# A change to a kernel

A Trainium2 kernel in raw Bass. Each change is traced through the code before it is run; then its result is given, and at the end why.

## The inputs

The reference program's inputs, by name, type and shape:

~~~text
x: float32 [64, 64, 512]
itok_B_0_7: int32 [64]
L0_cond_Wg: float32 [512, 2048]
L0_cond_Wu: float32 [512, 2048]
L0_cond_Wd: float32 [2048, 512]
L0_cond_Ag: float32 [8, 512, 16]
L0_cond_Bg: float32 [8, 16, 2048]
L0_cond_Au: float32 [8, 512, 16]
L0_cond_Bu: float32 [8, 16, 2048]
L0_cond_Ad: float32 [8, 2048, 16]
L0_cond_Bd: float32 [8, 16, 512]
L1_cond_weights: float32 [8, 64, 64]
~~~

## The kernel

This version passes the check below. Parts that the changes do not touch are left out, as marked.

~~~python
from contextlib import ExitStack
import concourse.bass as bass
from concourse import mybir
F32 = mybir.dt.float32
F32R = mybir.dt.float32r
I32 = mybir.dt.int32
ALU = mybir.AluOpType
ACT = mybir.ActivationFunctionType
P = 128
BATCH, SEQ, D, I = 64, 64, 512, 2048
ADAPTERS, RANK = 8, 16
CH = I // P
KT = D // P
GROUPS, GT, HALF = 4, 1024, 512
STEPS = GROUPS * CH
SLOTS = GT // SEQ
QUADS, QS = 4, 4
QT, QR = QS * SEQ, QS * RANK
BLK = 2 * HALF
WB = 2 * P
PIECE = 2
PIECES = CH // PIECE
BC = 2 * WB
GATHER = SLOTS * 2 * 16
PAIRS, PT = 16, 256
BAT = 4
BATS = CH // BAT
HD = D // 2
TR = 2 * RANK
ADA_LO, ADA_HI, HI0, ADB_HI, ADB_LO, HI1, LO0, LO1, WDC = 0, 32, 64, 320, 352, 384, 640, 896, 1152
B11, B12, B21, B22, T1, T2, T3, NT4 = range(8)
A11, A12, A22, S1, S2, S3, S4 = range(7)
XOPS = (B11, T1, T2, B21, T3, B22, NT4)
KIB4 = 4096
def cond_resid_kernel(nc, x, xg, idx, packed, wd, a_gu, b_gu, a_d, b_d, w1, slot_mask, tok_mask, eye, out):
    ctx = ExitStack()
    with ctx:
        def sem(name):
            return ctx.enter_context(nc.semaphore(name))
        slab = ctx.enter_context(nc.sbuf_tensor("slab", [P, 53208], F32))
        base = nc.sbuf_base - 53208 * 4
        def at(name, offset, shape, dt=F32):
            return nc.alloc_sbuf_tensor_at(name, shape, dt, offset=base + offset)
        xst = [at(f"xst{k}", k * KIB4, [P, BLK]) for k in range(8)]
# ... lines 45 to 55 left out
        bq = [at(f"bq{i}", 147456 + i * 16384, [P, QUADS, PIECE, BC], F32R) for i in range(2)]
        t_st = [[at(f"t_st{u}{i}", 180224 + i * 8192 + u * KIB4, [P, GT], F32R) for i in range(2)] for u in range(2)]
        a_all = at("a_all", 196608, [P, ADAPTERS, KT * 2, RANK])
        aq = at("aq", 200704, [P, KT * 2, QS, RANK])
        t_f = at("t_f", 202752, [P, QT])
        b_raw = at("b_raw", 204800, [P, PIECE, WB])
        b_hl = at("b_hl", 206848, [P, PIECE, BC], F32R)
# ... lines 63 to 87 left out
        ps = [ctx.enter_context(nc.psum_tensor(f"ps{i}", [P, 2 * D], F32)) for i in range(4)]
        RA = [ps[0][:, 0:D], ps[2][:, 0:D]]
        RB = [ps[0][:, D:2 * D], ps[2][:, D:2 * D]]
        RC = [ps[1][:, 0:D], ps[3][:, 0:D]]
        RD = ps[3][:, D:2 * D]
        RT = ps[1][:, D:2 * D]
        T_BANKS = [RT, RA[1], RB[1], RC[1]]
        h_dram = nc.dram_tensor("h_dram", (PAIRS, P, CH, PT), F32, kind="Internal").ap()
        b_dram = nc.dram_tensor("b_dram", (PIECES, ADAPTERS, RANK, PIECE * BC), F32, kind="Internal").ap()
        idx_in, a_in, const_in = sem("idx_in"), sem("a_in"), sem("const_in")
        x_in = [sem(f"x_in{k}") for k in range(4)]
        w_in = [sem(f"w_in{i}") for i in range(2)]
        b_in, b_stored = sem("b_in"), sem("b_stored")
        bq_in = [sem(f"bq_in{i}") for i in range(4)]
        h_stored = [sem(f"h_stored{i}") for i in range(2)]
        x_added, x_hi_done, x_lo_done = sem("x_added"), sem("x_hi_done"), sem("x_lo_done")
        w_added, w_hi_done, w_lo_done = sem("w_added"), sem("w_hi_done"), sem("w_lo_done")
        b_hi_done, b_lo_done = sem("b_hi_done"), sem("b_lo_done")
        a_gathered, t_done, t_masked = sem("a_gathered"), sem("t_done"), sem("t_masked")
        t_hi_done, t_lo_done = sem("t_hi_done"), sem("t_lo_done")
        p1_done, p2_done, p3_done, p4_done = sem("p1_done"), sem("p2_done"), sem("p3_done"), sem("p4_done")
        p5_done, p6_done, p7_done, l22_done = sem("p5_done"), sem("p6_done"), sem("p7_done"), sem("l22_done")
        p1_kept, p5_kept, u2_kept = sem("p1_kept"), sem("p5_kept"), sem("u2_kept")
        c11_done, u3_done, v22_done, c12_done = sem("c11_done"), sem("u3_done"), sem("v22_done"), sem("c12_done")
# ... lines 112 to 132 left out
        y_last_stored = sem("y_last_stored")
        def number(eng, b):
            return eng.value_load(idx_i[0:1, b:b + 1], min_val=0, max_val=ADAPTERS - 1)
        block = ctx.enter_context(nc.Block())
        @block.sync
        def _(sp):
            def load_w(s):
                if s >= 2:
                    sp.wait_ge(w_lo_done, 3 * (s - 2) + 1)
                sp.dma_start(raw[s % 2][:, :], packed[s % CH]).then_inc(w_in[s % 2], 16)
            def load_x(g):
                sp.wait_ge(x_lo_done, 7 * g)
                for k in range(4):
                    sp.dma_start(xst[k][:, :], xg[g, :, k]).then_inc(x_in[k], 16)
            def store_h(s):
                g, c = divmod(s, CH)
                sp.wait_ge(h1_done, s + 1)
                sp.wait_ge(h2_done, s + 1)
                sp.dma_start(h_dram[4 * g:4 * g + 4, :, c, :].rearrange("q p t -> p q t"),
                             h_f[s % 2][:, :].rearrange("p (q t) -> p q t", q=4)).then_inc(h_stored[s % 2], 16)
            def store_b(k):
                sp.wait_ge(b_lo_done, k + 1)
                sp.dma_start(b_dram[k].rearrange("a r c -> (a r) c"),
                             b_hl[:, :, :].bitcast(F32).rearrange("p k c -> p (k c)")).then_inc(b_stored, 16)
            slot_numbers = {}
            def gather_b(n, first, last):
                g, k = divmod(n, PIECES)
                if k == first == 0:
                    for b in range(SLOTS):
                        slot_numbers[b] = number(sp, g * SLOTS + b)
                sp.wait_ge(b_stored, 16 * (k + 1 if g == 0 else PIECES))
                if n >= 2:
                    sp.wait_ge(p4_done, 2 * n - 2)
                for b in range(first, last):
                    a = slot_numbers[b]
                    for half in range(2):
                        r = half * QR + (b % QS) * RANK
                        sp.dma_start(bq[n % 2][r:r + RANK, b // QS, :, :].bitcast(F32).rearrange("r k c -> r (k c)"),
                                     b_dram[k, bass.ds(a, 1)].rearrange("a r c -> (a r) c"))\
                            .then_inc(bq_in[n % 4], 16)
            def load_wd(c):
                if c == 0:
                    sp.wait_ge(p4_done, STEPS - CH)
                if c >= 4:
                    sp.wait_ge(wd_lo_done, c - 3)
                sp.dma_start(wd_raw[c % 4][:, :], wd[c]).then_inc(wd_in[c % 4], 16)
# ... lines 179 to 197 left out
            def load_bd(p):
# ... lines 199 to 202 left out
                for b in range(QS):
                    a = number(sp, p * QS + b)
                    for rep in range(3):
                        r = rep * TR + (b % 2) * RANK
                        sp.dma_start(bd_raw[p % 2][r:r + RANK, b // 2, :],
                                     b_d[bass.ds(a, 1)].rearrange("a r d -> (a r) d")).then_inc(bd_in[p % 2], 16)
            load_w(0)
            sp.dma_start(xst[B11][:, :], xg[0, :, B11]).then_inc(x_in[B11], 16)
            sp.dma_start(xst[B22][:, :], xg[0, :, B22]).then_inc(x_in[B22], 16)
            load_w(1)
            sp.wait_ge(idx_in, 16)
            store_b(0)
            gather_b(0, 0, SLOTS)
            for s in range(STEPS):
                if s + 2 < STEPS:
                    load_w(s + 2)
                if 0 < s < PIECES:
                    store_b(s)
                if s == 1:
                    gather_b(1, 0, SLOTS)
                if s >= 2 and s // 2 + 1 < GROUPS * PIECES:
                    at = s % 2 * (SLOTS // 2)
                    gather_b(s // 2 + 1, at, at + SLOTS // 2)
                if s >= 1:
                    store_h(s - 1)
                if s % CH == 2 and s // CH + 1 < GROUPS:
                    load_x(s // CH + 1)
                if s == STEPS - CH + 4:
# ... lines 231 to 255 left out
        @block.gpsimd
        def _(pool):
            def gather_a(g, q):
                if g + q:
                    pool.wait_ge(t_done, g * QUADS + q)
                for s in range(QS):
                    a = number(pool, g * SLOTS + q * QS + s)
                    pool.tensor_copy(aq[:, :, s, :], a_all[:, bass.ds(a, 1), :, :].rearrange("p a k r -> p (a k) r"))\
                        .then_inc(a_gathered, 1)
            def load_b(k):
                pool.wait_ge(b_lo_done, k)
                pool.dma_start(b_raw[:, :, :], b_gu[k]).then_inc(b_in, 16)
            def load_res(p):
                if p == 0:
                    pool.wait_ge(h1_done, STEPS)
                    pool.wait_ge(h2_done, STEPS)
                if p >= 2:
                    pool.wait_ge(y_done, 2 * (p - 1))
                pool.dma_start(xs[p % 2][:, :, :], x[p]).then_inc(res_in[p % 2], 16)
            def load_mix(p):
                if p >= 2:
                    pool.wait_ge(mix_lo_done, p - 1)
                for b in range(QS):
                    a = number(pool, p * QS + b)
                    r = SEQ * (b % 2)
                    pool.dma_start(mix[p % 2][r:r + SEQ, b // 2, r:r + SEQ],
                                   w1[bass.ds(a, 1)].rearrange("a c d -> (a c) d")).then_inc(mix_in[p % 2], 16)
            def store_y(p):
                for j in range(2):
                    pool.wait_ge(y_done, 2 * p + j + 1)
                    pool.dma_start(out[p, :, j], ys[p % 2][:, j, :]).then_inc(y_stored[p % 2], 16)
            pool.dma_start(b_raw[:, :, :], b_gu[0]).then_inc(b_in, 16)
            pool.wait_ge(idx_in, 16)
            pool.wait_ge(a_in, 16)
            for q in range(QUADS):
                gather_a(0, q)
            load_b(1)
            gather_a(1, 0)
            for k in range(2, 6):
                load_b(k)
            gather_a(1, 1)
            load_b(6)
            gather_a(1, 2)
            load_b(7)
            gather_a(1, 3)
            for g in range(2, GROUPS):
                for q in range(QUADS):
                    gather_a(g, q)
            load_res(0)
            for i in range(2):
                pool.wait_ge(h_stored[0], 16 * STEPS // 2)
                pool.memset(mix[i][:, :, :], 0.0).then_inc(mix_zero, 1)
            pool.wait_ge(mix_zero, 2)
            load_mix(0)
            for p in range(1, PAIRS):
                load_res(p)
                load_mix(p)
                store_y(p - 1)
            for i in range(2):
                pool.wait_ge(y_stored[i], 32 * ((PAIRS - i) // 2))
        @block.scalar
        def _(act):
            act.dma_start(idx_i[0:1, :], idx).then_inc(idx_in, 16)
            act.dma_start(xst[B12][:, :], xg[0, :, B12]).then_inc(x_in[B12], 16)
            act.dma_start(a_all[:, :, :, :], a_gu).then_inc(a_in, 16)
            act.dma_start(xst[B21][:, :], xg[0, :, B21]).then_inc(x_in[B21], 16)
            act.dma_start(smask[:, :], slot_mask).then_inc(const_in, 16)
            act.dma_start(tmask[:, :], tok_mask).then_inc(const_in, 16)
            act.dma_start(eye_f[:, :], eye).then_inc(const_in, 16)
            def hi(dst, src):
                return act.activation(dst, src, ACT.Copy)
            def x_hi(g, k):
                src = XOPS[k]
                if src < 4:
                    act.wait_ge(x_in[src], 16 * (g + 1))
                else:
                    act.wait_ge(x_added, 4 * g + (T3, T1, T2, NT4).index(src) + 1)
                if g:
                    freed = (p1_done, p5_done, p6_done, p2_done, p7_done, p3_done, p4_done)[k]
                    act.wait_ge(freed, CH * g)
                hi(xo_hi[k][:, :], xst[src][:, :]).then_inc(x_hi_done, 1)
            def w_hi_raw(s):
                act.wait_ge(w_in[s % 2], 16 * (s // 2 + 1))
                if s >= 2:
                    act.wait_ge(p4_done, s - 1)
                hi(w_hi[s % 2][:, 0:3 * WB], raw[s % 2][:, 0:3 * WB]).then_inc(w_hi_done, 1)
            def w_hi_sum(s, half):
                act.wait_ge(w_added, 4 * s + 3 + half)
                a = half * 2 * WB
                hi(w_hi[s % 2][:, 3 * WB + a:5 * WB + a], wsum[:, a:a + 2 * WB]).then_inc(w_hi_done, 1)
            def b_hi(k):
                act.wait_ge(b_in, 16 * (k + 1))
                if k:
                    act.wait_ge(b_stored, 16 * k)
                hi(b_hl[:, :, 0:WB], b_raw[:, :, :]).then_inc(b_hi_done, 1)
            def t_hi(g, q):
                i = g * QUADS + q
                act.wait_ge(t_masked, i + 1)
                cols = slice(q * QT, (q + 1) * QT)
                hi(t_st[0][g % 2][0:QR, cols], t_f[0:QR, :]).then_inc(t_hi_done, 1)
                hi(t_st[1][g % 2][QR:P, cols], t_f[QR:P, :]).then_inc(t_hi_done, 1)
            def keep_p1(s):
                act.wait_ge(p1_done, s + 1)
                if s:
                    act.wait_ge(h1_done, s)
                act.activation(p1_s[:, :], RA[s % 2], ACT.Copy).then_inc(p1_kept, 1)
            def keep_p5(s):
                act.wait_ge(p5_done, s + 1)
                if s:
                    act.wait_ge(u3_done, s)
                act.activation(p5_s[:, :], RC[s % 2], ACT.Copy).then_inc(p5_kept, 1)
            def keep_u2(s):
                act.wait_ge(p6_done, s + 1)
                if s:
                    act.wait_ge(h2_done, s)
                act.activation(u2_s[:, :], RA[s % 2], ACT.Copy).then_inc(u2_kept, 1)
            def silu_1(s):
                act.wait_ge(c11_done, s + 1)
                act.activation(p1_s[:, :], p1_s[:, :], ACT.Silu).then_inc(silu1_done, 1)
            def silu_2(s):
                act.wait_ge(c12_done, s + 1)
                act.activation(u2_s[:, :], u2_s[:, :], ACT.Silu).then_inc(silu2_done, 1)
# ... lines 378 to 441 left out
            def mix_split_hi(p):
                act.wait_ge(mix_in[p % 2], 16 * QS * (p // 2 + 1))
                if p >= 2:
                    act.wait_ge(mixed, 2 * (p - 1))
                hi(mix_hi[p % 2][:, :, :], mix[p % 2][:, :, :]).then_inc(mix_hi_done, 1)
            def x1_split_hi(p, j):
                act.wait_ge(x1_done, 2 * p + j + 1)
                if p:
                    act.wait_ge(mixed, 2 * (p - 1) + j + 1)
                hi(x1_hi[:, j, :], xs[p % 2][:, j, :]).then_inc(x1_hi_done, 1)
            x_hi(0, 0)
            w_hi_raw(0)
            w_hi_sum(0, 0)
            x_hi(0, 1)
            x_hi(0, 2)
            b_hi(0)
            keep_p1(0)
            w_hi_sum(0, 1)
            for q in range(QUADS):
                t_hi(0, q)
                x_hi(0, 3 + q)
            act.wait_ge(const_in, 48)
            hi(eye_r[:, :], eye_f[:, :])
            for s in range(STEPS):
                g, c = divmod(s, CH)
                more = s + 1 < STEPS
                first, last = c == 0 and g > 0, c == CH - 1 and g + 1 < GROUPS
                if more:
                    w_hi_raw(s + 1)
                if s:
                    keep_p1(s)
                if first:
                    x_hi(g, 4)
                keep_p5(s)
# ... lines 476 to 534 left out
        def _(dve):
            def lo(dst, src, hi):
                return dve.tensor_tensor(dst, src, hi.bitcast(F32), ALU.subtract)
            def x_add(g, k, half):
                dst, a, b, op = ((T3, B22, B12, ALU.subtract), (T1, B12, B11, ALU.subtract),
                                 (T2, B22, T1, ALU.subtract), (NT4, B21, T2, ALU.subtract))[k]
                for src in (a, b):
                    if src < 4:
                        dve.wait_ge(x_in[src], 16 * (g + 1))
                    else:
                        dve.wait_ge(x_added, 4 * g + k)
                cols = slice(0, BLK) if half is None else slice(half * HALF, (half + 1) * HALF)
                m = dve.tensor_tensor(xst[dst][:, cols], xst[a][:, cols], xst[b][:, cols], op)
                if half != 0:
                    m.then_inc(x_added, 1)
            def x_lo(g, k):
                dve.wait_ge(x_hi_done, 7 * g + k + 1)
                lo(xo_lo[k][:, :], xst[XOPS[k]][:, :], xo_hi[k][:, :]).then_inc(x_lo_done, 1)
            def w_add(s, k):
                r = raw[s % 2]
                c = [r[:, i * WB:(i + 1) * WB] for i in range(4)]
                w = [wsum[:, i * WB:(i + 1) * WB] for i in range(4)]
                if k == 0:
                    dve.wait_ge(w_in[s % 2], 16 * (s // 2 + 1))
                    if s:
                        dve.wait_ge(w_hi_done, 3 * s)
                    dve.tensor_tensor(w[0], c[3], c[2], ALU.add).then_inc(w_added, 1)
                if k == 1:
                    dve.tensor_tensor(w[2], c[0], c[3], ALU.subtract).then_inc(w_added, 1)
                if k == 2:
                    dve.wait_ge(w_added, 4 * s + 1)
                    dve.tensor_tensor(w[1], w[0], c[0], ALU.subtract).then_inc(w_added, 1)
                if k == 3:
                    dve.wait_ge(w_added, 4 * s + 3)
                    dve.tensor_tensor(w[3], c[1], w[1], ALU.subtract).then_inc(w_added, 1)
            def w_lo_raw(s):
                dve.wait_ge(w_hi_done, 3 * s + 1)
                lo(w_lo[s % 2][:, 0:3 * WB], raw[s % 2][:, 0:3 * WB], w_hi[s % 2][:, 0:3 * WB]).then_inc(w_lo_done, 1)
            def w_lo_sum(s, half):
                dve.wait_ge(w_hi_done, 3 * s + 2 + half)
                a, b = half * 2 * WB, 3 * WB + half * 2 * WB
                lo(w_lo[s % 2][:, b:b + 2 * WB], wsum[:, a:a + 2 * WB], w_hi[s % 2][:, b:b + 2 * WB])\
                    .then_inc(w_lo_done, 1)
            def b_lo(k):
                dve.wait_ge(b_hi_done, k + 1)
                lo(b_hl[:, :, WB:2 * WB], b_raw[:, :, :], b_hl[:, :, 0:WB]).then_inc(b_lo_done, 1)
            def t_mask(g, q):
                i = g * QUADS + q
                dve.wait_ge(t_done, i + 1)
                if i:
                    dve.wait_ge(t_lo_done, 2 * i)
                bank = T_BANKS[q] if g == 0 else RT
                dve.tensor_tensor(t_f[:, :].rearrange("p (b t) -> p b t", t=SEQ),
                                  bank[:, 0:QT].rearrange("p (b t) -> p b t", t=SEQ),
                                  smask[:, :].unsqueeze(2).to_broadcast([P, QS, SEQ]), ALU.mult).then_inc(t_masked, 1)
            def t_lo(g, q):
                i = g * QUADS + q
                cols = slice(q * QT, (q + 1) * QT)
                gate, up = t_st[0][g % 2], t_st[1][g % 2]
                dve.wait_ge(t_hi_done, 2 * i + 1)
                lo(gate[QR:P, cols], t_f[0:QR, :], gate[0:QR, cols]).then_inc(t_lo_done, 1)
                dve.wait_ge(t_hi_done, 2 * i + 2)
                lo(up[0:QR, cols], t_f[QR:P, :], up[QR:P, cols]).then_inc(t_lo_done, 1)
            def make_c11(s):
                dve.wait_ge(p2_done, s + 1)
                dve.wait_ge(p1_kept, s + 1)
                dve.tensor_tensor(p1_s[:, :], RB[s % 2], p1_s[:, :], ALU.add).then_inc(c11_done, 1)
            def make_u3(s):
                dve.wait_ge(p7_done, s + 1)
                dve.wait_ge(p5_kept, s + 1)
                if s:
                    dve.wait_ge(h2_done, s)
                dve.tensor_tensor(v22[:, :], RA[s % 2], p5_s[:, :], ALU.add).then_inc(u3_done, 1)
            def make_c22(s):
                dve.wait_ge(l22_done, s + 1)
                dve.wait_ge(u3_done, s + 1)
                dve.tensor_tensor(v22[:, :], RD, v22[:, :], ALU.add).then_inc(v22_done, 1)
            def make_c12(s):
                dve.wait_ge(p3_done, s + 1)
                dve.wait_ge(u2_kept, s + 1)
                dve.tensor_tensor(u2_s[:, :], RC[s % 2], u2_s[:, :], ALU.add).then_inc(c12_done, 1)
            def make_h2(s):
                if s >= 2:
                    dve.wait_ge(h_stored[s % 2], 16 * (s // 2))
                dve.wait_ge(silu2_done, s + 1)
                dve.wait_ge(v22_done, s + 1)
                dve.tensor_tensor(h_f[s % 2][:, HALF:GT], u2_s[:, :], v22[:, :], ALU.mult).then_inc(h2_done, 1)
            def make_h1(s):
                dve.wait_ge(silu1_done, s + 1)
                dve.wait_ge(p4_done, s + 1)
                dve.tensor_tensor(h_f[s % 2][:, 0:HALF], RA[s % 2], p1_s[:, :], ALU.mult).then_inc(h1_done, 1)
            def wd_lo(c):
# ... lines 627 to 672 left out
            def mix_split_lo(p):
                dve.wait_ge(mix_hi_done, p + 1)
                lo(mix_lo[p % 2][:, :, :], mix[p % 2][:, :, :], mix_hi[p % 2][:, :, :]).then_inc(mix_lo_done, 1)
            def x1_split_lo(p, j):
                dve.wait_ge(x1_hi_done, 2 * p + j + 1)
                lo(x1_lo[:, j, :], xs[p % 2][:, j, :], x1_hi[:, j, :]).then_inc(x1_lo_done, 1)
            x_lo(0, 0)
            w_add(0, 0)
            w_lo_raw(0)
            w_add(0, 1)
            w_add(0, 2)
            w_add(0, 3)
            w_lo_sum(0, 0)
            x_add(0, 0, None)
            x_add(0, 1, None)
            x_lo(0, 1)
            x_add(0, 2, None)
            x_lo(0, 2)
            b_lo(0)
            w_lo_sum(0, 1)
            dve.wait_ge(const_in, 48)
            for q in range(QUADS):
                t_mask(0, q)
                if q == 0:
                    x_add(0, 3, None)
                t_lo(0, q)
                x_lo(0, 3 + q)
            for s in range(STEPS):
                g, c = divmod(s, CH)
                more = s + 1 < STEPS
                first, last = c == 0 and g > 0, c == CH - 1 and g + 1 < GROUPS
                if s:
                    make_h2(s - 1)
                    make_h1(s - 1)
                if first:
                    x_lo(g, 4)
                if more:
# ... lines 710 to 721 left out
                    x_lo(g + 1, 1)
                if more:
                    w_lo_sum(s + 1, 1)
                if 0 < s < PIECES:
                    b_lo(s)
                if 5 <= c < 9 and g + 1 < GROUPS:
                    t_mask(g + 1, c - 5)
                if 8 <= c < 15 and g + 1 < GROUPS and c != 11:
# ... lines 730 to 791 left out
        def _(pe):
            def prod(bank, s, w, k, start):
                a = w * WB
                for kk in range(2):
                    wc, xc = slice(a + kk * P, a + (kk + 1) * P), slice(kk * HALF, (kk + 1) * HALF)
                    st = w_hi[s % 2][:, wc], w_lo[s % 2][:, wc]
                    mv = xo_hi[k][:, xc], xo_lo[k][:, xc]
                    pe.matmul(bank, st[0], mv[0], start=start and kk == 0, stop=False, skip_group_check=True)
                    pe.matmul(bank, st[0], mv[1], start=False, stop=False, skip_group_check=True)
                    m = pe.matmul(bank, st[1], mv[0], start=False, stop=kk == 1, skip_group_check=True)
                return m
            def lora(bank, s, u, pair, start):
                g, c = divmod(s, CH)
                b = bq[(s // PIECE) % 2]
                for part in range(2):
                    for i in range(2):
                        q = pair * 2 + i
                        a = part * WB + u * P
                        m = pe.matmul(bank[:, i * QT:(i + 1) * QT], b[:, q, c % PIECE, a:a + P],
                                      t_st[u][g % 2][:, q * QT:(q + 1) * QT], start=start and part == i == 0,
                                      stop=part == i == 1, skip_group_check=True)
                return m
            def lora_a(g, q):
                i = g * QUADS + q
                pe.wait_ge(a_gathered, QS * (i + 1))
                if q == 0:
                    for k in range(4):
                        pe.wait_ge(x_in[k], 16 * (g + 1))
                bank = T_BANKS[q] if g == 0 else RT
                if g:
                    pe.wait_ge(t_masked, i if q else 1)
                n = slice((q % 2) * QT, (q % 2 + 1) * QT)
                for k in range(KT):
                    src = xst[(B11, B12, B21, B22)[2 * (k // 2) + q // 2]][:, (k % 2) * HALF:(k % 2 + 1) * HALF]
                    m = pe.matmul(bank[:, 0:QT], aq[:, k * 2:k * 2 + 2, :, :].rearrange("p u s r -> p (u s r)"),
                                  src[:, n], start=k == 0, stop=k == KT - 1)
                m.then_inc(t_done, 1)
            def step(s):
                g, c = divmod(s, CH)
                par = s % 2
                new = c == 0
                pe.wait_ge(w_lo_done, 3 * s + 1)
                if new:
                    pe.wait_ge(x_lo_done, 7 * g + 1)
                if s == 1:
                    pe.wait_ge(t_masked, QUADS)
                if s >= 2:
                    pe.wait_ge(h1_done, s - 1)
                prod(RA[par], s, A11, 0, True).then_inc(p1_done, 1)
                pe.wait_ge(w_lo_done, 3 * s + 2)
                if new:
                    pe.wait_ge(x_lo_done, 7 * g + 2)
                if s >= 2:
                    pe.wait_ge(c12_done, s - 1)
                prod(RC[par], s, S1, 1, True).then_inc(p5_done, 1)
                if s == 0:
                    for q in range(QUADS):
                        lora_a(0, q)
                if s % PIECE == 0:
                    n = s // PIECE
                    pe.wait_ge(bq_in[n % 4], GATHER * (n // 4 + 1))
                if new:
                    pe.wait_ge(t_lo_done, 2 * QUADS * (g + 1))
                if s:
                    pe.wait_ge(v22_done, s)
                lora(RD, s, 1, 1, True).then_inc(l22_done, 1)
                pe.wait_ge(p1_kept, s + 1)
                if new:
                    pe.wait_ge(x_lo_done, 7 * g + 3)
                prod(RA[par], s, S2, 2, False).then_inc(p6_done, 1)
                if s >= 2:
                    pe.wait_ge(c11_done, s - 1)
                if new:
                    pe.wait_ge(x_lo_done, 7 * g + 4)
                prod(RB[par], s, A12, 3, True)
                lora(RB[par], s, 0, 0, False).then_inc(p2_done, 1)
                pe.wait_ge(u2_kept, s + 1)
                pe.wait_ge(w_lo_done, 3 * s + 3)
                if new:
                    pe.wait_ge(x_lo_done, 7 * g + 5)
                prod(RA[par], s, S3, 4, False).then_inc(p7_done, 1)
                pe.wait_ge(p5_kept, s + 1)
                if new:
                    pe.wait_ge(x_lo_done, 7 * g + 6)
                prod(RC[par], s, S4, 5, False)
                lora(RC[par], s, 0, 1, False).then_inc(p3_done, 1)
                pe.wait_ge(u3_done, s + 1)
                if new:
                    pe.wait_ge(x_lo_done, 7 * g + 7)
                prod(RA[par], s, A22, 6, False)
                lora(RA[par], s, 1, 0, False).then_inc(p4_done, 1)
                if 4 <= c < 8 and g + 1 < GROUPS:
                    lora_a(g + 1, c - 4)
# ... lines 885 to 923 left out
            def mix_tile(p, j):
# ... lines 925 to 928 left out
                pe.matmul(bank, mix_hi[p % 2][:, j, :], x1_hi[:, j, :], start=True, stop=False)
                pe.matmul(bank, mix_lo[p % 2][:, j, :], x1_hi[:, j, :], start=False, stop=False)
                pe.matmul(bank, mix_hi[p % 2][:, j, :], x1_lo[:, j, :], start=False, stop=True).then_inc(mixed, 1)
            for s in range(STEPS):
                step(s)
            for p in range(PAIRS):
                if p == 0:
# ... lines 936 to 972 left out
def kernel(x, itok_B_0_7, L0_cond_Wg, L0_cond_Wu, L0_cond_Wd, L0_cond_Ag, L0_cond_Bg, L0_cond_Au,
# ... lines 974 to 977 left out
    ar = np.ascontiguousarray
    xf = np.asarray(x).reshape(BATCH * SEQ, D)
    def quarter(w, half):
        rows = np.asarray(w)[half * 2 * P:(half + 1) * 2 * P]
        return rows.reshape(2, P, CH, P).transpose(2, 1, 0, 3).reshape(CH, P, 2 * P)
    def lora_a(a, n):
        return np.asarray(a).reshape(ADAPTERS, n, P, RANK).transpose(2, 0, 1, 3)
    def by_chunk(b):
        return np.asarray(b).reshape(ADAPTERS * RANK, PIECES, PIECE, P)
    arrays = {
        "x": ar(xf.reshape(PAIRS, 2, P, D).transpose(0, 2, 1, 3)),
        "xg": ar(xf.reshape(GROUPS, 2, HALF, 2, 2, P).transpose(0, 5, 3, 1, 4, 2).reshape(GROUPS, P, 4, BLK)),
# ... lines 990 to 992 left out
        "wd": ar(np.asarray(L0_cond_Wd).reshape(CH, P, D)),
        "a_gu": ar(np.stack([lora_a(L0_cond_Ag, KT), lora_a(L0_cond_Au, KT)], axis=3)
                   .reshape(P, ADAPTERS, KT * 2, RANK)),
        "b_gu": ar(np.stack([by_chunk(L0_cond_Bg), by_chunk(L0_cond_Bu)], axis=3).transpose(1, 0, 2, 3, 4)
                   .reshape(PIECES, P, PIECE, WB)),
        "a_d": ar(lora_a(L0_cond_Ad, CH).transpose(1, 0, 2, 3).reshape(ADAPTERS, P, CH * RANK)),
        "b_d": ar(np.asarray(L0_cond_Bd)),
        "w1": ar(np.asarray(L1_cond_weights)),
# ... lines 1001 to 1005 left out
    args = [nc.dram_tensor(n, a.shape, mybir.dt.from_np(a.dtype), kind="ExternalInput").ap()
            for n, a in arrays.items()]
    out = nc.dram_tensor("y_out_dram", (PAIRS, P, 2, D), F32, kind="ExternalOutput").ap()
# ... lines 1009 to 1013 left out
~~~

## The check

Each version is built for the chip and then run in the instruction-level simulator with its race detector on. The run must end, and the outputs must be finite and agree with the reference within bounds. A version can fail by a data race, a semaphore race, a deadlock, NaN or inf, wrong values, a read of memory that it has not written, or a refusal by the build. The simulator fills memory that was never written with NaN and refuses most reads of bytes that still belong to an earlier tile.

## Change 1, to the kernel above

~~~diff
--- before.py
+++ after.py
@@ -31,6 +31,7 @@
 B11, B12, B21, B22, T1, T2, T3, NT4 = range(8)
 A11, A12, A22, S1, S2, S3, S4 = range(7)
 XOPS = (B11, T1, T2, B21, T3, B22, NT4)
+X_ORDER = [(B11, B21, T1, T2, T3, B22, NT4)] + [XOPS] * (GROUPS - 1)
 KIB4 = 4096
 def cond_resid_kernel(nc, x, xg, idx, packed, wd, a_gu, b_gu, a_d, b_d, w1, slot_mask, tok_mask, eye, out):
     ctx = ExitStack()
@@ -56,7 +57,9 @@
         bq = [at(f"bq{i}", 147456 + i * 16384, [P, QUADS, PIECE, BC], F32R) for i in range(2)]
         t_st = [[at(f"t_st{u}{i}", 180224 + i * 8192 + u * KIB4, [P, GT], F32R) for i in range(2)] for u in range(2)]
         a_all = at("a_all", 196608, [P, ADAPTERS, KT * 2, RANK])
-        aq = at("aq", 200704, [P, KT * 2, QS, RANK])
+        aq = [at("aq", 200704, [P, KT * 2, QS, RANK])] + [at(f"aq{q}", 186368 + q * 2048, [P, KT * 2, QS, RANK])
+                                                        for q in range(1, QUADS)]
+        bq_raw = at("bq_raw", 139264, [P, QUADS, PIECE, WB])
         t_f = at("t_f", 202752, [P, QT])
         b_raw = at("b_raw", 204800, [P, PIECE, WB])
         b_hl = at("b_hl", 206848, [P, PIECE, BC], F32R)
@@ -97,10 +100,13 @@
         idx_in, a_in, const_in = sem("idx_in"), sem("a_in"), sem("const_in")
         x_in = [sem(f"x_in{k}") for k in range(4)]
         w_in = [sem(f"w_in{i}") for i in range(2)]
-        b_in, b_stored = sem("b_in"), sem("b_stored")
+        b_in, b_stored, bq_raw_in = sem("b_in"), sem("b_stored"), [sem(f"bq_raw_in{i}") for i in range(2)]
+        bq0_hi_done, bq0_lo_done = sem("bq0_hi_done"), sem("bq0_lo_done")
         bq_in = [sem(f"bq_in{i}") for i in range(4)]
         h_stored = [sem(f"h_stored{i}") for i in range(2)]
-        x_added, x_hi_done, x_lo_done = sem("x_added"), sem("x_hi_done"), sem("x_lo_done")
+        x_added = {k: sem(f"x_added_{n}") for k, n in ((T1, "t1"), (T2, "t2"), (T3, "t3"), (NT4, "nt4"))}
+        t3_first = sem("t3_first")
+        x_hi_done, x_lo_done = sem("x_hi_done"), sem("x_lo_done")
         w_added, w_hi_done, w_lo_done = sem("w_added"), sem("w_hi_done"), sem("w_lo_done")
         b_hi_done, b_lo_done = sem("b_hi_done"), sem("b_lo_done")
         a_gathered, t_done, t_masked = sem("a_gathered"), sem("t_done"), sem("t_masked")
@@ -133,12 +139,15 @@
         y_last_stored = sem("y_last_stored")
         def number(eng, b):
             return eng.value_load(idx_i[0:1, b:b + 1], min_val=0, max_val=ADAPTERS - 1)
+        def x_turn(g, k):
+            return 7 * g + X_ORDER[g].index(XOPS[k])
         block = ctx.enter_context(nc.Block())
         @block.sync
         def _(sp):
             def load_w(s):
                 if s >= 2:
                     sp.wait_ge(w_lo_done, 3 * (s - 2) + 1)
+                    sp.wait_ge(w_added, 4 * (s - 1))
                 sp.dma_start(raw[s % 2][:, :], packed[s % CH]).then_inc(w_in[s % 2], 16)
             def load_x(g):
                 sp.wait_ge(x_lo_done, 7 * g)
@@ -150,25 +159,27 @@
                 sp.wait_ge(h2_done, s + 1)
                 sp.dma_start(h_dram[4 * g:4 * g + 4, :, c, :].rearrange("q p t -> p q t"),
                              h_f[s % 2][:, :].rearrange("p (q t) -> p q t", q=4)).then_inc(h_stored[s % 2], 16)
-            def store_b(k):
-                sp.wait_ge(b_lo_done, k + 1)
-                sp.dma_start(b_dram[k].rearrange("a r c -> (a r) c"),
-                             b_hl[:, :, :].bitcast(F32).rearrange("p k c -> p (k c)")).then_inc(b_stored, 16)
             slot_numbers = {}
+            def gather_raw(b):
+                slot_numbers[b] = number(sp, b)
+                for half in range(2):
+                    r = half * QR + (b % QS) * RANK
+                    sp.dma_start(bq_raw[r:r + RANK, b // QS, :, :],
+                                 b_gu[0, bass.ds(slot_numbers[b], 1)].rearrange("a r k c -> (a r) k c"))\
+                        .then_inc(bq_raw_in[2 * b // SLOTS], 16)
             def gather_b(n, first, last):
                 g, k = divmod(n, PIECES)
                 if k == first == 0:
                     for b in range(SLOTS):
                         slot_numbers[b] = number(sp, g * SLOTS + b)
-                sp.wait_ge(b_stored, 16 * (k + 1 if g == 0 else PIECES))
+                sp.wait_ge(b_stored, 16 * (k if g == 0 else PIECES))
                 if n >= 2:
                     sp.wait_ge(p4_done, 2 * n - 2)
                 for b in range(first, last):
-                    a = slot_numbers[b]
                     for half in range(2):
                         r = half * QR + (b % QS) * RANK
                         sp.dma_start(bq[n % 2][r:r + RANK, b // QS, :, :].bitcast(F32).rearrange("r k c -> r (k c)"),
-                                     b_dram[k, bass.ds(a, 1)].rearrange("a r c -> (a r) c"))\
+                                     b_dram[k, bass.ds(slot_numbers[b], 1)].rearrange("a r c -> (a r) c"))\
                             .then_inc(bq_in[n % 4], 16)
             def load_wd(c):
                 if c == 0:
@@ -208,23 +219,20 @@
                                      b_d[bass.ds(a, 1)].rearrange("a r d -> (a r) d")).then_inc(bd_in[p % 2], 16)
             load_w(0)
             sp.dma_start(xst[B11][:, :], xg[0, :, B11]).then_inc(x_in[B11], 16)
-            sp.dma_start(xst[B22][:, :], xg[0, :, B22]).then_inc(x_in[B22], 16)
+            sp.dma_start(xst[B12][:, :], xg[0, :, B12]).then_inc(x_in[B12], 16)
             load_w(1)
             sp.wait_ge(idx_in, 16)
-            store_b(0)
-            gather_b(0, 0, SLOTS)
-            for s in range(STEPS):
+            for b in range(SLOTS):
+                gather_raw(b)
+            load_w(2)
+            gather_b(1, 0, SLOTS)
+            for s in range(1, STEPS):
                 if s + 2 < STEPS:
                     load_w(s + 2)
-                if 0 < s < PIECES:
-                    store_b(s)
-                if s == 1:
-                    gather_b(1, 0, SLOTS)
                 if s >= 2 and s // 2 + 1 < GROUPS * PIECES:
                     at = s % 2 * (SLOTS // 2)
                     gather_b(s // 2 + 1, at, at + SLOTS // 2)
-                if s >= 1:
-                    store_h(s - 1)
+                store_h(s - 1)
                 if s % CH == 2 and s // CH + 1 < GROUPS:
                     load_x(s // CH + 1)
                 if s == STEPS - CH + 4:
@@ -256,15 +264,29 @@
         @block.gpsimd
         def _(pool):
             def gather_a(g, q):
-                if g + q:
+                if g:
                     pool.wait_ge(t_done, g * QUADS + q)
                 for s in range(QS):
                     a = number(pool, g * SLOTS + q * QS + s)
-                    pool.tensor_copy(aq[:, :, s, :], a_all[:, bass.ds(a, 1), :, :].rearrange("p a k r -> p (a k) r"))\
+                    pool.tensor_copy(aq[q if g == 0 else 0][:, :, s, :], a_all[:, bass.ds(a, 1), :, :].rearrange("p a k r -> p (a k) r"))\
                         .then_inc(a_gathered, 1)
-            def load_b(k):
-                pool.wait_ge(b_lo_done, k)
-                pool.dma_start(b_raw[:, :, :], b_gu[k]).then_inc(b_in, 16)
+            def load_b(i):
+                if i:
+                    pool.wait_ge(b_lo_done, i)
+                pool.dma_start(b_raw[:, :, :], b_gu[(i + 1) % PIECES].rearrange("a r k c -> (a r) k c")).then_inc(b_in, 16)
+            def b_lo(i):
+                pool.wait_ge(b_hi_done, i + 1)
+                pool.tensor_tensor(b_hl[:, :, WB:2 * WB], b_raw[:, :, :], b_hl[:, :, 0:WB].bitcast(F32), ALU.subtract)\
+                    .then_inc(b_lo_done, 1)
+            def store_b(i):
+                pool.wait_ge(b_lo_done, i + 1)
+                pool.dma_start(b_dram[(i + 1) % PIECES].rearrange("a r c -> (a r) c"),
+                               b_hl[:, :, :].bitcast(F32).rearrange("p k c -> p (k c)")).then_inc(b_stored, 16)
+            def bq0_lo(pair):
+                q = slice(2 * pair, 2 * pair + 2)
+                pool.wait_ge(bq0_hi_done, pair + 1)
+                pool.tensor_tensor(bq[0][:, q, :, WB:2 * WB], bq_raw[:, q, :, :], bq[0][:, q, :, 0:WB].bitcast(F32),
+                                   ALU.subtract).then_inc(bq0_lo_done, 1)
             def load_res(p):
                 if p == 0:
                     pool.wait_ge(h1_done, STEPS)
@@ -284,20 +306,26 @@
                 for j in range(2):
                     pool.wait_ge(y_done, 2 * p + j + 1)
                     pool.dma_start(out[p, :, j], ys[p % 2][:, j, :]).then_inc(y_stored[p % 2], 16)
-            pool.dma_start(b_raw[:, :, :], b_gu[0]).then_inc(b_in, 16)
+            load_b(0)
+            pool.wait_ge(x_in[B12], 16)
+            pool.wait_ge(x_in[B22], 16)
+            pool.tensor_tensor(xst[T3][:, :], xst[B22][:, :], xst[B12][:, :], ALU.subtract).then_inc(t3_first, 1)
+            b_lo(0)
+            store_b(0)
             pool.wait_ge(idx_in, 16)
             pool.wait_ge(a_in, 16)
             for q in range(QUADS):
                 gather_a(0, q)
             load_b(1)
-            gather_a(1, 0)
-            for k in range(2, 6):
-                load_b(k)
-            gather_a(1, 1)
-            load_b(6)
-            gather_a(1, 2)
-            load_b(7)
-            gather_a(1, 3)
+            for pair in range(2):
+                bq0_lo(pair)
+            for i in range(1, PIECES):
+                b_lo(i)
+                store_b(i)
+                if i + 1 < PIECES:
+                    load_b(i + 1)
+                if 3 <= i < 7:
+                    gather_a(1, i - 3)
             for g in range(2, GROUPS):
                 for q in range(QUADS):
                     gather_a(g, q)
@@ -316,9 +344,9 @@
         @block.scalar
         def _(act):
             act.dma_start(idx_i[0:1, :], idx).then_inc(idx_in, 16)
-            act.dma_start(xst[B12][:, :], xg[0, :, B12]).then_inc(x_in[B12], 16)
+            act.dma_start(xst[B21][:, :], xg[0, :, B21]).then_inc(x_in[B21], 16)
+            act.dma_start(xst[B22][:, :], xg[0, :, B22]).then_inc(x_in[B22], 16)
             act.dma_start(a_all[:, :, :, :], a_gu).then_inc(a_in, 16)
-            act.dma_start(xst[B21][:, :], xg[0, :, B21]).then_inc(x_in[B21], 16)
             act.dma_start(smask[:, :], slot_mask).then_inc(const_in, 16)
             act.dma_start(tmask[:, :], tok_mask).then_inc(const_in, 16)
             act.dma_start(eye_f[:, :], eye).then_inc(const_in, 16)
@@ -328,8 +356,10 @@
                 src = XOPS[k]
                 if src < 4:
                     act.wait_ge(x_in[src], 16 * (g + 1))
+                elif g == 0 and src == T3:
+                    act.wait_ge(t3_first, 1)
                 else:
-                    act.wait_ge(x_added, 4 * g + (T3, T1, T2, NT4).index(src) + 1)
+                    act.wait_ge(x_added[src], g if src == T3 else g + 1)
                 if g:
                     freed = (p1_done, p5_done, p6_done, p2_done, p7_done, p3_done, p4_done)[k]
                     act.wait_ge(freed, CH * g)
@@ -343,11 +373,15 @@
                 act.wait_ge(w_added, 4 * s + 3 + half)
                 a = half * 2 * WB
                 hi(w_hi[s % 2][:, 3 * WB + a:5 * WB + a], wsum[:, a:a + 2 * WB]).then_inc(w_hi_done, 1)
-            def b_hi(k):
-                act.wait_ge(b_in, 16 * (k + 1))
-                if k:
-                    act.wait_ge(b_stored, 16 * k)
+            def b_hi(i):
+                act.wait_ge(b_in, 16 * (i + 1))
+                if i:
+                    act.wait_ge(b_stored, 16 * i)
                 hi(b_hl[:, :, 0:WB], b_raw[:, :, :]).then_inc(b_hi_done, 1)
+            def bq0_hi(pair):
+                q = slice(2 * pair, 2 * pair + 2)
+                act.wait_ge(bq_raw_in[pair], 16 * SLOTS)
+                hi(bq[0][:, q, :, 0:WB], bq_raw[:, q, :, :]).then_inc(bq0_hi_done, 1)
             def t_hi(g, q):
                 i = g * QUADS + q
                 act.wait_ge(t_masked, i + 1)
@@ -449,27 +483,42 @@
                 if p:
                     act.wait_ge(mixed, 2 * (p - 1) + j + 1)
                 hi(x1_hi[:, j, :], xs[p % 2][:, j, :]).then_inc(x1_hi_done, 1)
-            x_hi(0, 0)
+            def x_first(op):
+                x_hi(0, XOPS.index(op))
+            x_first(B11)
             w_hi_raw(0)
+            x_first(B21)
+            b_hi(0)
             w_hi_sum(0, 0)
-            x_hi(0, 1)
-            x_hi(0, 2)
-            b_hi(0)
             keep_p1(0)
+            x_first(T1)
+            x_first(T2)
             w_hi_sum(0, 1)
-            for q in range(QUADS):
-                t_hi(0, q)
-                x_hi(0, 3 + q)
+            x_first(T3)
+            x_first(B22)
+            t_hi(0, 0)
+            keep_p5(0)
+            x_first(NT4)
+            t_hi(0, 1)
+            keep_u2(0)
+            w_hi_raw(1)
+            t_hi(0, 2)
+            bq0_hi(0)
+            w_hi_sum(1, 0)
+            t_hi(0, 3)
+            w_hi_sum(1, 1)
+            bq0_hi(1)
+            silu_1(0)
+            silu_2(0)
             act.wait_ge(const_in, 48)
             hi(eye_r[:, :], eye_f[:, :])
-            for s in range(STEPS):
+            for s in range(1, STEPS):
                 g, c = divmod(s, CH)
                 more = s + 1 < STEPS
                 first, last = c == 0 and g > 0, c == CH - 1 and g + 1 < GROUPS
                 if more:
                     w_hi_raw(s + 1)
-                if s:
-                    keep_p1(s)
+                keep_p1(s)
                 if first:
                     x_hi(g, 4)
                 keep_p5(s)
@@ -542,13 +591,13 @@
                     if src < 4:
                         dve.wait_ge(x_in[src], 16 * (g + 1))
                     else:
-                        dve.wait_ge(x_added, 4 * g + k)
+                        dve.wait_ge(x_added[src], g + 1)
                 cols = slice(0, BLK) if half is None else slice(half * HALF, (half + 1) * HALF)
                 m = dve.tensor_tensor(xst[dst][:, cols], xst[a][:, cols], xst[b][:, cols], op)
                 if half != 0:
-                    m.then_inc(x_added, 1)
+                    m.then_inc(x_added[dst], 1)
             def x_lo(g, k):
-                dve.wait_ge(x_hi_done, 7 * g + k + 1)
+                dve.wait_ge(x_hi_done, x_turn(g, k) + 1)
                 lo(xo_lo[k][:, :], xst[XOPS[k]][:, :], xo_hi[k][:, :]).then_inc(x_lo_done, 1)
             def w_add(s, k):
                 r = raw[s % 2]
@@ -575,9 +624,6 @@
                 a, b = half * 2 * WB, 3 * WB + half * 2 * WB
                 lo(w_lo[s % 2][:, b:b + 2 * WB], wsum[:, a:a + 2 * WB], w_hi[s % 2][:, b:b + 2 * WB])\
                     .then_inc(w_lo_done, 1)
-            def b_lo(k):
-                dve.wait_ge(b_hi_done, k + 1)
-                lo(b_hl[:, :, WB:2 * WB], b_raw[:, :, :], b_hl[:, :, 0:WB]).then_inc(b_lo_done, 1)
             def t_mask(g, q):
                 i = g * QUADS + q
                 dve.wait_ge(t_done, i + 1)
@@ -614,7 +660,9 @@
                 dve.wait_ge(u2_kept, s + 1)
                 dve.tensor_tensor(u2_s[:, :], RC[s % 2], u2_s[:, :], ALU.add).then_inc(c12_done, 1)
             def make_h2(s):
-                if s >= 2:
+                if s < 2:
+                    dve.wait_ge(bq0_lo_done, 2)
+                else:
                     dve.wait_ge(h_stored[s % 2], 16 * (s // 2))
                 dve.wait_ge(silu2_done, s + 1)
                 dve.wait_ge(v22_done, s + 1)
@@ -676,34 +724,47 @@
             def x1_split_lo(p, j):
                 dve.wait_ge(x1_hi_done, 2 * p + j + 1)
                 lo(x1_lo[:, j, :], xs[p % 2][:, j, :], x1_hi[:, j, :]).then_inc(x1_lo_done, 1)
-            x_lo(0, 0)
-            w_add(0, 0)
+            def x_first(op):
+                x_lo(0, XOPS.index(op))
+            x_first(B11)
             w_lo_raw(0)
-            w_add(0, 1)
-            w_add(0, 2)
-            w_add(0, 3)
+            x_first(B21)
+            for k in range(4):
+                w_add(0, k)
+            x_add(0, 1, None)
             w_lo_sum(0, 0)
-            x_add(0, 0, None)
-            x_add(0, 1, None)
-            x_lo(0, 1)
             x_add(0, 2, None)
-            x_lo(0, 2)
-            b_lo(0)
+            x_first(T1)
+            x_first(T2)
             w_lo_sum(0, 1)
             dve.wait_ge(const_in, 48)
-            for q in range(QUADS):
-                t_mask(0, q)
-                if q == 0:
-                    x_add(0, 3, None)
-                t_lo(0, q)
-                x_lo(0, 3 + q)
-            for s in range(STEPS):
+            t_mask(0, 0)
+            x_first(T3)
+            t_lo(0, 0)
+            x_add(0, 3, None)
+            x_first(B22)
+            t_mask(0, 1)
+            x_first(NT4)
+            t_lo(0, 1)
+            for k in range(4):
+                w_add(1, k)
+            w_lo_raw(1)
+            t_mask(0, 2)
+            make_u3(0)
+            t_lo(0, 2)
+            w_lo_sum(1, 0)
+            t_mask(0, 3)
+            t_lo(0, 3)
+            w_lo_sum(1, 1)
+            make_c11(0)
+            make_c22(0)
+            make_c12(0)
+            for s in range(1, STEPS):
                 g, c = divmod(s, CH)
                 more = s + 1 < STEPS
                 first, last = c == 0 and g > 0, c == CH - 1 and g + 1 < GROUPS
-                if s:
-                    make_h2(s - 1)
-                    make_h1(s - 1)
+                make_h2(s - 1)
+                make_h1(s - 1)
                 if first:
                     x_lo(g, 4)
                 if more:
@@ -722,8 +783,6 @@
                     x_lo(g + 1, 1)
                 if more:
                     w_lo_sum(s + 1, 1)
-                if 0 < s < PIECES:
-                    b_lo(s)
                 if 5 <= c < 9 and g + 1 < GROUPS:
                     t_mask(g + 1, c - 5)
                 if 8 <= c < 15 and g + 1 < GROUPS and c != 11:
@@ -820,12 +879,49 @@
                 bank = T_BANKS[q] if g == 0 else RT
                 if g:
                     pe.wait_ge(t_masked, i if q else 1)
+                a = aq[q if g == 0 else 0]
                 n = slice((q % 2) * QT, (q % 2 + 1) * QT)
                 for k in range(KT):
                     src = xst[(B11, B12, B21, B22)[2 * (k // 2) + q // 2]][:, (k % 2) * HALF:(k % 2 + 1) * HALF]
-                    m = pe.matmul(bank[:, 0:QT], aq[:, k * 2:k * 2 + 2, :, :].rearrange("p u s r -> p (u s r)"),
+                    m = pe.matmul(bank[:, 0:QT], a[:, k * 2:k * 2 + 2, :, :].rearrange("p u s r -> p (u s r)"),
                                   src[:, n], start=k == 0, stop=k == KT - 1)
                 m.then_inc(t_done, 1)
+            def step_0():
+                def ready(op):
+                    pe.wait_ge(x_lo_done, x_turn(0, XOPS.index(op)) + 1)
+                pe.wait_ge(w_lo_done, 1)
+                ready(B11)
+                prod(RA[0], 0, A11, 0, True).then_inc(p1_done, 1)
+                ready(B21)
+                prod(RB[0], 0, A12, 3, True)
+                lora_a(0, 0)
+                lora_a(0, 1)
+                pe.wait_ge(w_lo_done, 2)
+                ready(T1)
+                prod(RC[0], 0, S1, 1, True).then_inc(p5_done, 1)
+                lora_a(0, 2)
+                pe.wait_ge(p1_kept, 1)
+                ready(T2)
+                prod(RA[0], 0, S2, 2, False).then_inc(p6_done, 1)
+                lora_a(0, 3)
+                pe.wait_ge(u2_kept, 1)
+                pe.wait_ge(w_lo_done, 3)
+                ready(T3)
+                prod(RA[0], 0, S3, 4, False).then_inc(p7_done, 1)
+                pe.wait_ge(p5_kept, 1)
+                ready(B22)
+                prod(RC[0], 0, S4, 5, False)
+                pe.wait_ge(u3_done, 1)
+                ready(NT4)
+                prod(RA[0], 0, A22, 6, False)
+                pe.wait_ge(bq0_lo_done, 1)
+                pe.wait_ge(t_lo_done, 4)
+                lora(RB[0], 0, 0, 0, False).then_inc(p2_done, 1)
+                lora(RA[0], 0, 1, 0, False).then_inc(p4_done, 1)
+                pe.wait_ge(bq0_lo_done, 2)
+                pe.wait_ge(t_lo_done, 2 * QUADS)
+                lora(RD, 0, 1, 1, True).then_inc(l22_done, 1)
+                lora(RC[0], 0, 0, 1, False).then_inc(p3_done, 1)
             def step(s):
                 g, c = divmod(s, CH)
                 par = s % 2
@@ -844,16 +940,12 @@
                 if s >= 2:
                     pe.wait_ge(c12_done, s - 1)
                 prod(RC[par], s, S1, 1, True).then_inc(p5_done, 1)
-                if s == 0:
-                    for q in range(QUADS):
-                        lora_a(0, q)
                 if s % PIECE == 0:
                     n = s // PIECE
-                    pe.wait_ge(bq_in[n % 4], GATHER * (n // 4 + 1))
+                    pe.wait_ge(bq_in[n % 4], GATHER * (n // 4 + (n % 4 > 0)))
                 if new:
                     pe.wait_ge(t_lo_done, 2 * QUADS * (g + 1))
-                if s:
-                    pe.wait_ge(v22_done, s)
+                pe.wait_ge(v22_done, s)
                 lora(RD, s, 1, 1, True).then_inc(l22_done, 1)
                 pe.wait_ge(p1_kept, s + 1)
                 if new:
@@ -929,7 +1021,8 @@
                 pe.matmul(bank, mix_hi[p % 2][:, j, :], x1_hi[:, j, :], start=True, stop=False)
                 pe.matmul(bank, mix_lo[p % 2][:, j, :], x1_hi[:, j, :], start=False, stop=False)
                 pe.matmul(bank, mix_hi[p % 2][:, j, :], x1_lo[:, j, :], start=False, stop=True).then_inc(mixed, 1)
-            for s in range(STEPS):
+            step_0()
+            for s in range(1, STEPS):
                 step(s)
             for p in range(PAIRS):
                 if p == 0:
@@ -983,7 +1076,7 @@
     def lora_a(a, n):
         return np.asarray(a).reshape(ADAPTERS, n, P, RANK).transpose(2, 0, 1, 3)
     def by_chunk(b):
-        return np.asarray(b).reshape(ADAPTERS * RANK, PIECES, PIECE, P)
+        return np.asarray(b).reshape(ADAPTERS, RANK, PIECES, PIECE, P)
     arrays = {
         "x": ar(xf.reshape(PAIRS, 2, P, D).transpose(0, 2, 1, 3)),
         "xg": ar(xf.reshape(GROUPS, 2, HALF, 2, 2, P).transpose(0, 5, 3, 1, 4, 2).reshape(GROUPS, P, 4, BLK)),
@@ -993,8 +1086,8 @@
         "wd": ar(np.asarray(L0_cond_Wd).reshape(CH, P, D)),
         "a_gu": ar(np.stack([lora_a(L0_cond_Ag, KT), lora_a(L0_cond_Au, KT)], axis=3)
                    .reshape(P, ADAPTERS, KT * 2, RANK)),
-        "b_gu": ar(np.stack([by_chunk(L0_cond_Bg), by_chunk(L0_cond_Bu)], axis=3).transpose(1, 0, 2, 3, 4)
-                   .reshape(PIECES, P, PIECE, WB)),
+        "b_gu": ar(np.stack([by_chunk(L0_cond_Bg), by_chunk(L0_cond_Bu)], axis=4)
+                   .transpose(2, 0, 1, 3, 4, 5).reshape(PIECES, ADAPTERS, RANK, PIECE, WB)),
         "a_d": ar(lora_a(L0_cond_Ad, CH).transpose(1, 0, 2, 3).reshape(ADAPTERS, P, CH * RANK)),
         "b_d": ar(np.asarray(L0_cond_Bd)),
         "w1": ar(np.asarray(L1_cond_weights)),
~~~

### Trace

1. The hunks, in order.
- Constants: `X_ORDER`, with a group 0 turn order of its own.
- Buffers: `aq` becomes four tensors, with `aq1..3` at 188416, 190464 and 192512. `bq_raw` is at 139264.
- Semaphores: `bq_raw_in[2]`, `bq0_hi_done`, `bq0_lo_done`, `t3_first`, and four `x_added`.
- `x_turn`; `load_w` gains a `w_added` wait.
- SP: `store_b` removed, `gather_raw` added, `b_stored` counts shifted by one, step 0 peeled.
- Pool: takes T3 of group 0, `b_lo`, `store_b` and `bq0_lo`; pieces are loaded in the order 1..7,0.
- ACT: DMAs reordered, `b_hi(i)`, `bq0_hi`, step 0 peeled.
- DVE: `b_lo` removed, waits per operand, `make_h2` waits on `bq0_lo_done`, step 0 peeled.
- PE: `aq[q]`, `step_0`, the `bq_in` count.
- Host: `b_gu` becomes `(PIECES, ADAPTERS, RANK, PIECE, WB)`.

2. Do the `aq` tensors overlap live data? Each holds 8*4*16 floats = 2048 bytes, so `aq1..3` cover 188416..194560. `t_st[0][1]` is 188416..192512 and `t_st[1][1]` is 192512..196608, both used first by group 1. Their first writer is `t_hi(1,0)`, after `t_mask(1,0)`, which waits `t_done` 5, so the group 0 `lora_a` reads (t_done 4) are over. `t_hi` and `t_lo` together rewrite all rows of both. `gather_a(1,0)` reuses `aq[0]` after `t_done` 4. Closed.

3. Who owns 139264..147456? `bq_raw` is 4*2*256*4 = 8192 bytes and ends where `bq[0]` starts. The placing lines are left out. Summing sizes gives xst 32768, xo 57344, raw 8192, wsum 4096, w_hi/w_lo 28672 and four 2048-byte keeps, together 139264, and then two `h_f` of 4096. That fits the new wait in `make_h2`: `if s < 2: dve.wait_ge(bq0_lo_done, 2)`. `make_h1(0)` follows `make_h2(0)` on the same DVE queue. Both `bq0_lo` reads, and the ACT reads before them, are thus finished before `h_f` is written.

4. Is `bq_raw` filled and counted properly? Slots 0..7 increment `bq_raw_in[0]`, and 8..15 increment `[1]`, since `2*b//SLOTS` is 0 or 1. Each gets 8*2*16 = 256, and ACT waits `16 * SLOTS` = 256. Pair 0 is quads 0,1, which is slots 0..7. Rows `half*64 + (b%4)*16` cover all 128. `bq0_hi` writes columns 0:256 and `bq0_lo` writes 256:512, the layout `lora` reads by `part * WB + u * P`. Their quad and piece dims have steps 1024 and 512, at most three free dims, in SBUF, so legal for Pool and ACT.

5. Is the host layout right? The stack gives (A,R,PIECES,PIECE,2,P), and transpose(2,0,1,3,4,5) gives (PIECES,A,R,PIECE,2,P). This is the former order with adapter and rank split. `b_gu[0, ds(a,1)]` is 16 rows of 2x256, matching its destination.

6. Piece counts. `store_b(i)` stores piece (i+1)%8. Piece k, for k = 1..7, is the k-th store, and `gather_b` waits 16*k: n=1 waits 16, n=7 waits 112. From n=8 it waits 128, which includes piece 0. `bq_in[0]` no longer receives n=0: n=4 waits 512*1, n=8 512*2, n=28 512*7. For n=1 it is 512 and for n=5 1024. Counts agree.

7. Can `bq[0]` be overwritten early, now that `step_0` increments `p4_done` before the RD and RC loras? n=2 waits `p4_done` 2. That is the last product of step 1, and the Trainium skill (TensorE: Matmul & The Clock Gate) states that matmuls complete in program order, so the step 0 loras are done as well.

8. The b ring. Pool `b_lo(i)` waits `b_hi_done` i+1; `store_b(i)` waits `b_lo_done` i+1; `load_b(i+1)` waits `b_lo_done` i+1; ACT `b_hi(i+1)` waits `b_in` 16(i+2) and `b_stored` 16(i+1). Every overwrite of `b_raw` and `b_hl` is covered. The Trainium skill (GPSIMD Engine Reference) warns that Pool order is no barrier across cores. `b_lo` reads partition-aligned data, and its DMA waits on the semaphore.

9. Turns of x. ACT issues B11, B21, T1, T2, T3, B22, NT4, and DVE follows the same order, equal to `X_ORDER[0]`. `x_turn` gives B21=1, T1=2, T2=3, T3=4, B22=5, NT4=6. Later groups give 7g+k as before. T3 in group 0 waits `t3_first`; in group 1 it waits `x_added[T3]` 1, the first DVE increment. T2 waits `x_added[T1]`, and NT4 waits `x_added[T2]`. Pool waits both inputs of T3. `load_x(1)` follows `store_h(1)`, whose waits trail all `step_0` matmul reads of xst.

10. Turns of w. DVE runs `w_add(1,*)` before `w_lo_raw(1)`. `w_hi_done` on ACT still runs raw0, sum00, sum01, raw1, sum10, sum11 = 1..6. `load_w(2)` waits `w_lo_done` 1 and `w_added` 4; `load_w(3)` waits 4 and 8. Thus `raw` is free even where the adds trail the low part. `w_add(1,0)` waits `w_hi_done` 3 before overwriting wsum.

11. Does the peeled step 0 lock up?
- ACT: B11, raw, B21, b_hi(0), sum00, then `keep_p1` needs p1 (w_lo 1, B11), met. T1 and T2 come from DVE adds issued before their low parts. T3 comes from Pool.
- `t_hi(0,0)` needs `t_mask(0,0)`, so `lora_a(0,0)`: Pool gathers after `b_lo(0)`, which ACT's `b_hi(0)` released, and PE has passed B21.
- `keep_p5` needs S1: w_lo 2 and T1, met. NT4 needs `x_add(0,3)`, after `t_lo(0,0)`, met.
- `t_hi(0,1)` follows DVE B22. `keep_u2` needs p6: p1_kept, T2, `lora_a(0,2)`, met.
- DVE `w_lo_raw(1)` follows ACT's raw1. `make_u3(0)` needs p7: u2_kept, w_lo 3, T3.
- `t_hi(0,2)` precedes `t_lo(0,2)`; `w_hi_sum(1,0)` precedes `t_hi(0,3)`, matching DVE's `w_lo_sum(1,0)` before `t_mask(0,3)`.
- PE ends on `bq0_lo_done` 2 and `t_lo_done` 8, both independent of silu. c11, c22, c12, then silu finish. No cycle.

12. PSUM in `step_0`. RA[0] takes A11, S2, S3, A22, each after p1_kept, u2_kept, u3_done. RB[0] starts with A12 and receives lora later with start False; no other start touches that bank in between. The temporary banks are RT, RA[1], RB[1], RC[1], and step 1 waits `t_masked` 4. RD has its own bank and starts once. RC[0] waits p5_kept. The next users in step 2 wait h1_done 1, c12_done 1, c11_done 1. No two engines use a bank without a wait between them.

13. Middle trips of Pool. After piece stores i=3..6 come `gather_a(1,0..3)`, waiting `t_done` 4..7. `gather_a(1,1)` needs PE step 4, which needs only piece 2 (i=1) and `a_gathered` 20, given at i=3. i=7 needs `t_done` 7 from step 6, while piece 0 is next needed at step 16. The ACT loop lines calling `b_hi` are left out; the `0 < s < PIECES` condition beside the removed DVE `b_lo` suggests one per step. On that rate `b_hi(7)` needs `store_b(6)`, which follows `t_done` 6 from step 5. No cycle.

14. Weighing. No fault was found. The riskiest new access is `bq_raw` sharing bytes with `h_f`, closed by `dve.wait_ge(bq0_lo_done, 2)`. Next is the reuse of group 1's `t_st` for `aq1..3`, closed by `t_mask(1,0)` waiting `t_done` 5. What remains open is the left-out ACT and DVE loop bodies. The forecast is a pass.

Verdict before the run: it passes the check (chance of passing: 83 in 100).

### Result

The version passed the check. It also gave the right result on a Trainium2 chip.

## Why change 1 passed

A near version failed with a data race:

~~~text
RaceCondition: Single-core race (core 0)
WRITE(raw0_71) without proper synchronization with prior op READ(raw0_71) which is DVE instruction #5, but this WRITE is only synchronized with DVE instructions through #2. The current op is SDMA packets on HWDGE queue of SP (qSPDynamicHW) engines 0,1,2,3,4,5,6,7,8,9,10,11,12,13,14,15 (#36 on engine 0).
Prior Instruction I-10933 : DVE TensorTensor out=[dt.float32@wsum_73_set+512:[[1024, 128], [1, 256]]] in=[dt.float32@raw0_71_set:[[1024, 128], [1, 256]], dt.float32@raw0_71_set+768:[[1024, 128], [1, 256]]] op=AluOpType.subtract  update:S[w_added]++1
[cut]
~~~

From that version to this one:

~~~diff
--- before.py
+++ after.py
@@ -101,5 +101,5 @@
         x_in = [sem(f"x_in{k}") for k in range(4)]
         w_in = [sem(f"w_in{i}") for i in range(2)]
-        b_in, b_stored, bq_raw_in = sem("b_in"), sem("b_stored"), sem("bq_raw_in")
+        b_in, b_stored, bq_raw_in = sem("b_in"), sem("b_stored"), [sem(f"bq_raw_in{i}") for i in range(2)]
         bq0_hi_done, bq0_lo_done = sem("bq0_hi_done"), sem("bq0_lo_done")
         bq_in = [sem(f"bq_in{i}") for i in range(4)]
@@ -148,4 +148,5 @@
                 if s >= 2:
                     sp.wait_ge(w_lo_done, 3 * (s - 2) + 1)
+                    sp.wait_ge(w_added, 4 * (s - 1))
                 sp.dma_start(raw[s % 2][:, :], packed[s % CH]).then_inc(w_in[s % 2], 16)
             def load_x(g):
@@ -166,5 +167,5 @@
                     sp.dma_start(bq_raw[r:r + RANK, b // QS, :, :],
                                  b_gu[0, bass.ds(slot_numbers[b], 1)].rearrange("a r k c -> (a r) k c"))\
-                        .then_inc(bq_raw_in, 16)
+                        .then_inc(bq_raw_in[2 * b // SLOTS], 16)
             def gather_b(n, first, last):
                 g, k = divmod(n, PIECES)
@@ -380,5 +381,5 @@
             def bq0_hi(pair):
                 q = slice(2 * pair, 2 * pair + 2)
-                act.wait_ge(bq_raw_in, 16 * 2 * SLOTS // 2 * (pair + 1))
+                act.wait_ge(bq_raw_in[pair], 16 * SLOTS)
                 hi(bq[0][:, q, :, 0:WB], bq_raw[:, q, :, :]).then_inc(bq0_hi_done, 1)
             def t_hi(g, q):
~~~

The change could most easily have broken at `load_w(2)`, a DMA into `raw[0]`. DVE runs `w_lo_raw(0)`, which gives `w_lo_done` 1, before all four `w_add(0, k)`, and those still read `raw[0]`. The old wait for s=2, `3 * (s - 2) + 1` = 1, therefore covers none of them. The added `sp.wait_ge(w_added, 4 * (s - 1))` asks for 4, which is all four adds of step 0.

The near version lacks that line. Its message names a `wsum` write at +512 from `raw0` at +0 and +768 by subtract. That is `w_add(0, 1)`, the fifth DVE instruction after two low parts (B11, raw), the B21 low part and `w_add(0, 0)`. Synchronization through #2 is exactly `w_lo_raw(0)`. The write, on SP's queue, is `load_w(2)`: only `load_w` of an even step writes `raw[0]`, `load_w(0)` waits for nothing, and of the rest only s=2 waits for `w_lo_done` 1.

In the earlier kernel `w_add(0, 1..3)` also followed `w_lo_raw(0)`. There SP passed `store_b(0)` first. Its wait on `b_lo_done` 1 came from a DVE `b_lo(0)` queued after the adds. The change removed that wait along with the block. The rule, from code and message, is that a semaphore count covers only work up to the instruction that increments it.

The trace in hindsight. The forecast was right. Step 10 decided it: it set `w_lo_done` 1 beside `w_added` 4 and saw that the adds can trail the low part. It did not name what had protected `load_w(2)` before, the SP wait in `store_b(0)`. Step 14 ranked `bq_raw` over `h_f` first, while the near run broke at `raw[0]`. Step 3 inferred the place of `h_f` from sizes (139264 up to 147456), and step 13 guessed the ACT calls of `b_hi`, both from left-out lines. The pass settles, for the simulator, that these raise no race or deadlock; the chip run gave right results too.

To carry over. When a change moves a block with its waits off the queue that issues a DMA, check every later DMA there that overwrites a buffer: its own wait, or a wait or an explicit drain still ahead of it on that queue, must cover every compute reader of those bytes, not just an earlier one.
